# A change to a kernel

A Trainium2 kernel in raw Bass. Each change is traced through the code before it is run; then its result is given, and at the end why.

## The inputs

The reference program's inputs, by name, type and shape:

~~~text
x: float32 [1, 2048, 256]
ctx_1024: float32 [1, 1601, 256]
mask_BxSxS2_ik1: int32 [1, 2048, 1601]
L0_attn_W_in: float32 [256, 1024]
L0_attn_conv_w: float32 [512, 4]
L0_attn_conv_b: float32 [512]
L0_attn_W_x: float32 [512, 32]
L0_attn_W_dt: float32 [16, 512]
L0_attn_b_dt: float32 [512]
L0_attn_A_log: float32 [512, 16]
L0_attn_D: float32 [512]
L0_attn_W_out: float32 [512, 256]
L0_xattn_Wq: float32 [256, 256]
L0_xattn_bq: float32 [256]
L0_xattn_Wk: float32 [256, 256]
L0_xattn_bk: float32 [256]
L0_xattn_Wv: float32 [256, 256]
L0_xattn_bv: float32 [256]
L0_ffn_router_w: float32 [256, 16]
L0_ffn_router_bias: float32 [16]
L0_ffn_expert_gate_w: float32 [15, 256, 128]
L0_ffn_expert_up_w: float32 [15, 256, 128]
L0_ffn_expert_down_w: float32 [15, 128, 256]
L0_ffn_conv_w: float32 [128, 256, 3]
L0_ffn_shared_up_w: float32 [256, 128]
L0_ffn_shared_down_w: float32 [128, 256]
~~~

## The kernel

This version passes the check below. Parts that the changes do not touch are left out, as marked.

~~~python
import concourse.bass as bass
from concourse import mybir
from contextlib import ExitStack
F32 = mybir.dt.float32
F32R = mybir.dt.float32r
I32 = mybir.dt.int32
U32 = mybir.dt.uint32
ALU = mybir.AluOpType
ACT = mybir.ActivationFunctionType
AXX = mybir.AxisListType.X
ds = bass.ds
P = 128
BANK = 512
SEQ = 2048
DM = 256
KE = DM // P
NT = SEQ // P
EPS = 1e-5
DI = 512
KM = DI // P
NS = 16
NTAP = 4
CH = BANK
CHT = CH // P
NQ = SEQ // CH
QC = P // 32
NG = NS // QC
TILES = KM * NG * QC
STEPS = KM * NG
PE_LAST = 58
NB, NDA, NDT, NH = 8, 5, 5, 3
SHIFT = 20
PE_XNT, PE_X, PE_C = 1, (5, 6, 15, 17), (8, 12, 19, 23)
PE_PROJ, PE_Z, PE_XS, PE_BR, PE_V = (27, 28, 30, 31), (33, 34, 36, 37), 42, (45, 46, 49, 50), (52, 53, 58, 60)
ACT_NORM, ACT_XT, ACT_X, ACT_C, ACT_SILU = -2, 7, (11, 12, 21, 23), (16, 20, 27, 31), 33
ACT_Z, ACT_XS, ACT_BR, ACT_V, ACT_ZS = (39, 40, 42, 43), 49, (52, 53, 56, 57), (58, 60, 64, 66), 76
ACT_Z0, ACT_ZS0 = (2, 3, 5, 6), 12
DVE_MOM, DVE_RES, DVE_DT, DVE_NEXT = -18, (29, 30, 32, 33), (56, 58, 62, 64), 40
PREPS = 18
PE_PREP, ACT_PREP = [34 + 2 * n for n in range(PREPS)], [41 + 2 * n for n in range(PREPS)]
POOL_RSTD, POOL_U = -8, (65, 67, 71, 73)
SLOTS = range(-20, 80)
def front_time(q, k):
    return 4 + k * 3 // 5 if q == 1 else TILES * (q - 1) - SHIFT + k
def front_slots(t, first=1):
    return [(q, k) for q in range(first, NQ + 1) for k in SLOTS if front_time(q, k) == t and (q > 1 or k >= 0)]
SK = 1601
KC = (SK + P - 1) // P
SKP = KC * P
SKE = SK + SK % 2
NEG = -1.0e10
SCALE = 1.0 / 16.0
NE = 16
NX = NE - 1
FI = 128
KS = 3
NCH = SEQ // BANK
WE = 2 * KE * FI + DM
BF16 = mybir.dt.bfloat16
ROW = DM + 2
NTILE = 46
NPAIR = NTILE // 2
XT, YT = 4, 3
YB, HALF = 4, 2
AWAY = 1.0e6
STRIDE = SEQ + P
ZERO_AT = (3, 5, 7, 9)
FILLS = 1 + len(ZERO_AT)
LOGIT_STEP, RANK_STEP = 6, 8
ACT_EXPERTS, ACT_PADS = (9, 10, 11, 12, 13, 14), 7
def chain(eng, sem, base):
    n = [0]
    def link(ins):
        n[0] += 1
        ins.then_inc(sem, 1)
        eng.wait_ge(sem, base + n[0])
    return link, n
def scan_block(nc, x, w, x_res, shared, following, load_next, clear_next, make_pad, ident, power, ps):
    with ExitStack() as ctx:
        def sb(name, shape, dt=F32, stack=ctx):
            return stack.enter_context(nc.sbuf_tensor(name, shape, dt))
        def sem(name):
            return ctx.enter_context(nc.semaphore(name))
# ... lines 84 to 109 left out
        b_in = sb("b_in", [P, NB, CH])
        h = sb("h", [P, NH * QC, CH])
        dt, u = dt_u[:, :, 0, :], dt_u[:, :, 1, :]
        dt_rep, u_rep = rep[:, :, :, 0, :], rep[:, :, :, 1, :]
        psF = ps[:, 0:2 * BANK].rearrange("p (s n) -> p s n", s=2)
        psY = ps[:, 2 * BANK:3 * BANK]
        psA = ps[:, 3 * BANK:8 * BANK].rearrange("p (s n) -> p s n", s=NDA)
        psL = [psF[:, 0, 0:DM], psF[:, 1, 0:DM]] + [psA[:, t % NDA, 0:DM] for t in (TILES * NQ - 5, TILES * NQ - 4)]
        x_in, x_rest, s_win, s_small, s_zero, s_alog = sem("x_in"), sem("x_rest"), [sem("w_x_in"), sem("w_z_in")], sem("small_in"), sem("zeroed"), sem("alog_in")
        pick_ready, diag_ready = sem("pick_ready"), sem("diag_ready")
        s_conv, s_wout = sem("conv_in"), sem("w_out_in")
        ident_ok = sem("ident_ok")
        a_exp, consts_ready = sem("a_exp"), sem("consts_ready")
        dve_link, act_link = sem("dve_link"), sem("act_link")
        mv_ready, rstd_ready = sem("mv_ready"), sem("rstd_ready")
        shift_ready = sem("shift_ready")
        xn_ready, xnT_ps, xnT_ready = sem("xn_ready"), sem("xnT_ps"), sem("xnT_ready")
        x_ps, x_evac, c_ps, c_evac, z_ps, z_evac = sem("x_ps"), sem("x_evac"), sem("c_ps"), sem("c_evac"), sem("z_ps"), sem("z_evac")
        tap_done, conv_done, xc_ready, zs_ready = sem("tap_done"), sem("conv_done"), sem("xc_ready"), sem("zs_ready")
        xs_ps, xs_ready, br_ps, br_ready = sem("xs_ps"), sem("xs_ready"), sem("br_ps"), sem("br_ready")
        exp_v, neg_abs, v_ps, v_evac, sp_ready, dt_ready, u_ready = sem("exp_v"), sem("neg_abs_ready"), sem("v_ps"), sem("v_evac"), sem("sp_ready"), sem("dt_ready"), sem("u_ready")
        rep_in = [[sem(f"rep_in{i}_{j}") for j in range(QC)] for i in range(2)]
        b_ready, exp_ready, scanned = sem("b_ready"), sem("exp_ready"), sem("scanned")
        saved, skipped, summed, gated = sem("saved"), sem("skipped"), sem("summed"), sem("gated")
        proj_ps, x1_done = sem("proj_ps"), sem("x1_done")
        next_moments, next_pow, prep_ps, prep_done = sem("next_moments"), sem("next_pow"), sem("prep_ps"), sem("prep_done")
        C_COLS = [(k, a, min(a + BANK, SKP)) for a in range(0, SKP, BANK) for k in range(KE)]
        C_FIRST, QK, FOLD, V_FIRST = 1, 1 + len(C_COLS), 2 + len(C_COLS), 3 + len(C_COLS)
        rep_pool = sem("rep_pool")
        def rep_sem(n, j):
            return rep_pool if n == 0 and j == QC - 1 else rep_in[n % 2][j]
        def rep_count(n, j):
            return (n // 2 + (0 if j == QC - 1 and n % 2 == 0 and n else 1)) * QC * 16
        def spread(eng, n, j):
            for r in range(QC):
                eng.dma_start(rep[32 * r:32 * r + 32, n % 2, j, :, :],
                              dt_u[32 * j:32 * j + 32, n % NDT, :, :]).then_inc(rep_sem(n, j), 16)
        block = ctx.enter_context(nc.Block())
        @block.sync
        def _(sp_):
            xv = x[0].rearrange("(n p) d -> p n d", p=P)
            sp_.dma_start(x_res[:, 0:CHT, :], xv[:, 0:CHT, :]).then_inc(x_in, 16)
            sp_.dma_start(w_in[:, :, 0:DI], w["W_in"][:, 0:DI].rearrange("(k p) n -> p k n", p=P)).then_inc(s_win[0], 16)
            sp_.dma_start(conv_w[:, :, :], w["conv_w"].rearrange("(m p) k -> p m k", p=P)).then_inc(s_conv, 16)
            sp_.dma_start(conv_b[:, :], w["conv_b"].rearrange("(m p) -> p m", p=P), allow_slow_non_contiguous=True).then_inc(s_conv, 16)
            for q in range(QC):
                sp_.dma_start(a_log[32 * q:32 * q + 32, :, :],
                              w["A_log"].rearrange("(b p) n -> p b n", p=32)).then_inc(s_alog, 16)
            sp_.dma_start(d_skip[:, :], w["D"].rearrange("(m p) -> p m", p=P), allow_slow_non_contiguous=True).then_inc(s_small, 16)
            sp_.dma_start(w_x[:, :, :], w["W_x"].rearrange("(m p) n -> p m n", p=P)).then_inc(s_small, 16)
            sp_.wait_ge(s_zero, 1)
            for m in range(KM):
                sp_.dma_start(w_dt[32 * m:32 * m + NS, :], w["W_dt"]).then_inc(s_small, 16)
            sp_.dma_start(b_dt[:, :], w["b_dt"].rearrange("(m p) -> p m", p=P), allow_slow_non_contiguous=True).then_inc(s_small, 16)
            sp_.dma_start(w_in[:, :, DI:], w["W_in"][:, DI:].rearrange("(k p) n -> p k n", p=P)).then_inc(s_win[1], 16)
            sp_.dma_start(x_res[:, CHT:, :], xv[:, CHT:, :]).then_inc(x_rest, 16)
# ... lines 166 to 178 left out
        def _(pool):
# ... lines 180 to 182 left out
            pool.memset(eps[:, :], EPS)
            pool.memset(ident[:, :], 0.0).then_inc(ident_ok, 1)
            pool.wait_ge(ident_ok, 1)
            pool.affine_select(out=ident[:, :], in_=ident[:, :], compare_op=ALU.not_equal, fill=1.0, base=0,
                               pattern=[[-1, P]], channel_multiplier=1).then_inc(ident_ok, 1)
            def inverse_deviation(q):
                pool.wait_ge(mv_ready, q + 1)
                pool.wait_ge(xn_ready, q)
                pool.tensor_tensor(rstd[:, :], mv[:, :, 1], eps[:, :], ALU.add).then_inc(rstd_ready, 1)
                pool.wait_ge(rstd_ready, 2 * q + 1)
                pool.tensor_tensor(rstd[:, :], rstd[:, :], power[:, 0:CHT], ALU.pow).then_inc(rstd_ready, 1)
                if q >= 2:
                    pool.wait_ge(rstd_ready, 2 * (q + 1))
                    pool.tensor_tensor(shift[:, :], mv[:, :, 0], rstd[:, :], ALU.mult).then_inc(shift_ready, 1)
                    pool.wait_ge(shift_ready, 2 * q - 3)
                    pool.tensor_scalar(shift[:, :], shift[:, :], -1.0, None, ALU.mult).then_inc(shift_ready, 1)
# ... lines 199 to 213 left out
            for t in range(TILES * NQ):
# ... lines 215 to 228 left out
                for c, k in front_slots(t):
                    if k == POOL_RSTD and 2 <= c < NQ:
                        inverse_deviation(c)
                    if k in POOL_U and c < NQ:
                        i = KM * c + POOL_U.index(k)
                        pool.wait_ge(dt_ready, i + 1)
                        pool.tensor_tensor(u[:, i % NDT, :], dt[:, i % NDT, :], xc[c % 2][:, i % KM, :], ALU.mult).then_inc(u_ready, 1)
            pool.wait_ge(next_moments, 1)
            pool.tensor_tensor(next_rstd[:, 0:2], next_mv[:, 0:2, 1], eps[:, 0:2], ALU.add).then_inc(next_pow, 1)
            pool.wait_ge(next_pow, 1)
            pool.tensor_tensor(next_rstd[:, 0:2], next_rstd[:, 0:2], power[:, 0:2], ALU.pow)
        @block.scalar
        def _(act):
            link, _n = chain(act, act_link, 0)
            def evac_x(q, m):
                act.wait_ge(x_ps, KM * q + m + 1)
                act.activation(xp[:, m, NTAP - 1:], psF[:, m % 2, :], ACT.Copy).then_inc(x_evac, 1)
            def evac_z(q, m):
                if q >= 2:
                    act.wait_ge(proj_ps, CHT * (q - 1))
                act.wait_ge(z_ps, KM * q + m + 1)
                act.activation(zs[q % 2][:, m, :], psF[:, m % 2, :], ACT.Copy).then_inc(z_evac, 1)
            def evac_b(q, g):
                act.wait_ge(br_ps, NG * q + g + 1)
                if q >= 2:
                    act.wait_ge(b_ready, TILES * (q - 1))
                act.activation(b_rep[q % 2][:, g, :], psF[:, (g + 1) % 2, :], ACT.Copy).then_inc(br_ready, 1)
            def silu_z(q):
                act.wait_ge(z_evac, KM * (q + 1))
                act.activation(zs[q % 2][:, :, :], zs[q % 2][:, :, :], ACT.Silu).then_inc(zs_ready, 1)
                act.preload_act_table_set("natural_log_exp_and_others")
            def front(q, k):
# ... lines 261 to 267 left out
                if k == ACT_XT:
                    act.wait_ge(xnT_ps, q + 1)
                    act.wait_ge(z_ps, KM * q)
                    act.activation(xnT[:, :, :], psF, ACT.Copy).then_inc(xnT_ready, 1)
                    act.wait_ge(conv_done, KM)
                    act.wait_ge(c_ps, KM * (q - 1))
# ... lines 274 to 276 left out
                if k in ACT_C:
                    m = ACT_C.index(k)
                    act.wait_ge(c_ps, KM * (q - 1) + m + 1)
                    if q >= 2:
                        act.wait_ge(skipped, KM * (q - 1))
                    act.activation(xc[q % 2][:, m, :], psF[:, m % 2, :], ACT.Identity, bias=conv_b[:, m:m + 1]).then_inc(c_evac, 1)
                if k in ACT_Z:
                    evac_z(q, ACT_Z.index(k))
                if k == ACT_SILU:
                    act.wait_ge(c_evac, KM * q)
                    act.activation(xc[q % 2][:, :, :], xc[q % 2][:, :, :], ACT.Silu).then_inc(xc_ready, KM)
                    act.preload_act_table_set("natural_log_exp_and_others")
                if k == ACT_ZS:
                    silu_z(q)
                if k == ACT_XS:
                    act.wait_ge(xs_ps, q + 1)
                    act.wait_ge(br_ps, NG * q)
                    act.activation(xs[:, :], psF[:, 0, :], ACT.Copy).then_inc(xs_ready, 1)
                if k in ACT_V:
                    m = ACT_V.index(k)
                    n = KM * q + m
                    act.wait_ge(v_ps, n + 1)
                    act.activation(dt[:, n % NDT, :], psF[:, (m + 1) % 2, :], ACT.Abs, bias=b_dt[:, m:m + 1]).then_inc(v_evac, 1)
                    act.activation(psF[:, (m + 1) % 2, :], psF[:, (m + 1) % 2, :], ACT.Relu, bias=b_dt[:, m:m + 1])
                    act.wait_ge(v_evac, n + 1)
                    act.activation(dt[:, n % NDT, :], dt[:, n % NDT, :], ACT.Exp, scale=-1.0).then_inc(exp_v, 1)
                    act.wait_ge(exp_v, n + 1)
                    act.activation(dt[:, n % NDT, :], dt[:, n % NDT, :], ACT.Ln, bias=1.0).then_inc(sp_ready, 1)
                if k in ACT_BR:
                    evac_b(q, ACT_BR.index(k))
            def prepare(n):
                if n == 0:
                    act.wait_ge(proj_ps, CHT * (NQ - 1))
                    act.wait_ge(b_ready, TILES * (NQ - 1))
                act.wait_ge(prep_ps, n + 1)
                src = psF[:, n % 2, :]
                if n == 0:
                    dst = wvT[:, :, :].rearrange("p k n -> p (k n)")
                elif n < QK:
                    k, a, b = C_COLS[n - C_FIRST]
                    src, dst = src[:, 0:b - a], c_all[:, k, a:b]
                elif n == QK:
                    dst = wqk[:, :, :].rearrange("p k n -> p (k n)")
                elif n == FOLD:
                    src, dst = src[:, 0:1 + DM + KE], fold[:, 0:1 + DM + KE]
                else:
                    a = 2 * (n - V_FIRST)
                    b = min(a + 2, KC)
                    src, dst = src[:, 0:(b - a) * DM], v_all[:, a:b, :].rearrange("p c n -> p (c n)")
                act.activation(dst, src, ACT.Copy).then_inc(prep_done, 1)
            act.preload_act_table_set("natural_log_exp_and_others")
            act.wait_ge(xnT_ps, 1)
            act.activation(xnT[:, :, :], psF, ACT.Copy).then_inc(xnT_ready, 1)
            act.wait_ge(s_alog, 16 * QC)
            act.activation(a_log[:, :, :], a_log[:, :, :], ACT.Exp).then_inc(a_exp, 1)
# ... lines 332 to 340 left out
            act.wait_ge(xs_ps, 1)
            act.activation(xs[:, :], psF[:, 0, :], ACT.Copy).then_inc(xs_ready, 1)
            act.preload_act_table_set("natural_log_exp_and_others")
            for m in range(KM):
                act.wait_ge(neg_abs, m + 1)
                act.activation(u[:, m, :], u[:, m, :], ACT.Exp).then_inc(exp_v, 1)
                act.wait_ge(exp_v, m + 1)
                act.activation(u[:, m, :], u[:, m, :], ACT.Ln, bias=1.0).then_inc(sp_ready, 1)
                if m % 2:
                    evac_b(0, m - 1)
                    evac_b(0, m)
            act.wait_ge(consts_ready, 1)
            for t in range(TILES * NQ):
# ... lines 354 to 362 left out
                if t % QC == 0 and 0 <= e < STEPS * (NQ - 1):
                    act.activation(hlast[:, QC * (e % STEPS):QC * (e % STEPS) + QC],
                                   h[:, QC * (e % NH):QC * (e % NH) + QC, CH - 1], ACT.Copy).then_inc(saved, 1)
                if t in ACT_Z0:
                    evac_z(0, ACT_Z0.index(t))
# ... lines 368 to 375 left out
        def _(dve):
            link, _n = chain(dve, dve_link, 0)
            def moments(q):
                dve.wait_ge(x_in if q == 0 else x_rest, 16)
                dve.wait_ge(xn_ready, q)
                for t in range(CHT):
                    last = dve.bn_stats(stats[:, t, :], x_res[:, q * CHT + t, :])
                link(last)
                for t in range(CHT):
                    last = dve.bn_aggr(mv[:, t, :], stats[:, t, :])
                last.then_inc(mv_ready, 1)
            def normalize(q):
                dve.wait_ge(rstd_ready, 2 * (q + 1))
                dve.wait_ge(xnT_ps, q)
                for t in range(CHT):
                    last = dve.tensor_scalar(xn[:, t, :], x_res[:, q * CHT + t, :],
                                             mv[:, t, 0:1], rstd[:, t:t + 1], ALU.subtract, ALU.mult)
                last.then_inc(xn_ready, 1)
            def residual(t, out):
                row = x_res[:, t, :]
                dve.wait_ge(proj_ps, t + 1)
                dve.tensor_tensor(row, out, row, ALU.add).then_inc(x1_done, 1)
            def step_and_input(m):
                dve.wait_ge(sp_ready, m + 1)
                dve.scalar_tensor_tensor(dt[:, m, :], dt[:, m, :], 0.0, u[:, m, :], ALU.max, ALU.add).then_inc(dt_ready, 1)
                dve.wait_ge(dt_ready, m + 1)
                dve.tensor_tensor(u[:, m, :], dt[:, m, :], xc[0][:, m, :], ALU.mult).then_inc(u_ready, 1)
            def gate(n):
                q, m = n // KM, n % KM
                dve.wait_ge(summed, NG * (n + 1))
                dve.wait_ge(zs_ready, q + 1)
                dve.tensor_tensor(zs[q % 2][:, m, :], psY, zs[q % 2][:, m, :], ALU.mult).then_inc(gated, 1)
# ... lines 408 to 431 left out
            for m in range(KM):
                dve.wait_ge(v_ps, m + 1)
                dve.tensor_scalar(dt[:, m, :], psF[:, (m + 1) % 2, :], b_dt[:, m:m + 1], None, ALU.add).then_inc(v_evac, 1)
                dve.wait_ge(v_evac, m + 1)
                dve.scalar_tensor_tensor(u[:, m, :], dt[:, m, :], -1.0, dt[:, m, :], ALU.mult, ALU.min).then_inc(neg_abs, 1)
                if m % 2:
                    step_and_input(m - 1)
                    step_and_input(m)
            normalize(1)
            for t in range(TILES * NQ):
                q, k, s, j = t // TILES, t % TILES, t // QC, t % QC
                if j == 0 and s >= NH:
                    dve.wait_ge(summed, s - NH + 1)
                    if s - NH < STEPS * (NQ - 1):
                        dve.wait_ge(saved, s - NH + 1)
                dve.wait_ge(b_ready, t + 1)
                dve.wait_ge(exp_ready, t + 1)
                dve.tensor_tensor_scan(h[:, QC * (s % NH) + j, :], psA[:, t % NDA, :], b_in[:, t % NB, :],
                                       hlast[:, k:k + 1], ALU.mult, ALU.add).then_inc(scanned, 1)
                if t % 16 == 2 and t > 16:
                    gate(t // 16 - 1)
                for c, f in front_slots(t, 2):
                    if f in DVE_RES:
                        i = DVE_RES.index(f)
                        residual(CHT * (c - 2) + i, psF[:, i % 2, 0:DM])
                    if f == DVE_MOM and c < NQ:
                        moments(c)
                for c, f in front_slots(t):
                    if f in DVE_DT and c < NQ:
                        i = DVE_DT.index(f)
                        d = dt[:, (KM * c + i) % NDT, :]
                        dve.wait_ge(sp_ready, KM * c + i + 1)
                        dve.tensor_tensor(d, psF[:, (i + 1) % 2, :], d, ALU.add).then_inc(dt_ready, 1)
                if q == NQ - 1 and k == DVE_NEXT:
                    dve.wait_ge(x1_done, NT - CHT)
                    for i in range(2):
                        last = dve.bn_stats(next_stats[:, i, :], x_res[:, i, :])
                    link(last)
                    for i in range(2):
                        last = dve.bn_aggr(next_mv[:, i, :], next_stats[:, i, :])
                    last.then_inc(next_moments, 1)
            gate(KM * NQ - 1)
            for t in range(CHT):
                residual(CHT * (NQ - 1) + t, psL[t])
        @block.tensor
        def _(pe):
            def normal(q):
                pe.wait_ge(xn_ready, q + 1)
                for t in range(CHT):
                    for n in range(KE):
                        last = pe.transpose(psF[:, n, t * P:(t + 1) * P], xn[:, t, n * P:(n + 1) * P], ident[:, :])
                last.then_inc(xnT_ps, 1)
            def w_in_product(m, part):
                for n in range(KE):
                    last = pe.matmul(psF[:, m % 2, :], w_in[:, n, part * DI + m * P:part * DI + (m + 1) * P], xnT[:, n, :],
                                     start=(n == 0), stop=(n == KE - 1))
                return last
            def x_part(q, m):
                pe.wait_ge(xnT_ready, q + 1)
                if m >= 2 and q:
                    pe.wait_ge(c_evac, KM * (q - 1) + m - 1)
                elif m >= 2:
                    pe.wait_ge(x_evac, m - 1)
                w_in_product(m, 0).then_inc(x_ps, 1)
            def convolve(q, m):
                pe.wait_ge(x_evac, KM * q + m + 1)
                for n in range(NTAP):
                    last = pe.matmul(psF[:, m % 2, :], conv_d[:, m, n, :], xp[:, m, n:n + CH], start=(n == 0), stop=(n == NTAP - 1))
                last.then_inc(c_ps, 1)
            def project(q, t):
                pe.wait_ge(gated, KM * (q + 1))
                pe.wait_ge(s_wout, 16)
                for m in range(KM):
                    last = pe.matmul(psF[:, t % 2, 0:DM], zs[q % 2][:, m, t * P:(t + 1) * P], w_out[:, m, :],
                                     start=(m == 0), stop=(m == KM - 1))
                last.then_inc(proj_ps, 1)
            def last_project(t, blocks):
                for m in blocks:
                    last = pe.matmul(psL[t], zs[(NQ - 1) % 2][:, m, t * P:(t + 1) * P], w_out[:, m, :],
                                     start=(m == 0), stop=(m == KM - 1))
                return last
            def small_product(q):
                pe.wait_ge(xc_ready, KM * (q + 1))
                for m in range(KM):
                    last = pe.matmul(psF[32 * m:32 * m + 32, 0, :], w_x[:, m, :], xc[q % 2][:, m, :],
                                     start=True, stop=True)
                last.then_inc(xs_ps, 1)
            def step_size(q, m):
                pe.wait_ge(xs_ready, q + 1)
                if m >= 2 and q:
                    pe.wait_ge(dt_ready, KM * q + m - 1)
                elif q:
                    pe.wait_ge(br_ready, NG * q + m + 3)
                pe.matmul(psF[:, (m + 1) % 2, :], w_dt[:, m * P:(m + 1) * P], xs[:, :], start=True, stop=True).then_inc(v_ps, 1)
            def spread_b(q, g):
                if g >= 2 and q:
                    pe.wait_ge(br_ready, NG * q + g - 1)
                pe.matmul(psF[:, (g + 1) % 2, :], pick_b[:, QC * g:QC * g + QC, :].rearrange("p n d -> p (n d)"), xs[:, :],
                          start=True, stop=True).then_inc(br_ps, 1)
            def front(q, k):
                if k in PE_PROJ and q >= 2:
                    t = PE_PROJ.index(k)
                    if q == NQ:
                        pe.wait_ge(dt_ready, KM * NQ)
                    elif t < 2:
                        pe.wait_ge(c_evac, KM * (q - 1) + 3 + t)
                    if t >= 2:
                        pe.wait_ge(x1_done, CHT * (q - 2) + t - 1)
                    project(q - 2, t)
                if q == NQ:
                    if k in PE_PREP:
                        prepare(PE_PREP.index(k))
                    return
                if k == PE_XNT:
                    pe.wait_ge(dt_ready, KM * q)
                    pe.wait_ge(z_evac, KM * q)
                    normal(q)
                if k in PE_X:
                    x_part(q, PE_X.index(k))
                if k in PE_C:
                    if q == 1:
                        pe.wait_ge(diag_ready, 1)
                    convolve(q, PE_C.index(k))
                if k in PE_Z:
                    m = PE_Z.index(k)
                    if m >= 2:
                        pe.wait_ge(z_evac, KM * q + m - 1)
                    elif q >= 2:
                        pe.wait_ge(x1_done, CHT * (q - 2) + 3 + m)
                    else:
                        pe.wait_ge(c_evac, 3 + m)
                    w_in_product(m, 1).then_inc(z_ps, 1)
                if k == PE_XS:
                    pe.wait_ge(z_evac, KM * q + 3)
                    small_product(q)
                if k in PE_V:
                    step_size(q, PE_V.index(k))
                if k in PE_BR:
                    if k == PE_BR[0]:
                        pe.wait_ge(xs_ready, q + 1)
                        pe.wait_ge(z_evac, KM * q + 4)
                    spread_b(q, PE_BR.index(k))
            def prepare(n):
                if n == 0:
                    pe.wait_ge(x1_done, CHT * (NQ - 1))
                    pe.wait_ge(w_here, 48)
                if n >= 2:
                    pe.wait_ge(prep_done, n - 1)
                out = psF[:, n % 2, :]
                if n == 0:
                    for k in range(KE):
                        for a in range(KE):
                            last = pe.transpose(out[:, k * DM + a * P:k * DM + (a + 1) * P], w_raw[:, 2, a, k * P:(k + 1) * P], ident[:, :])
                elif n < QK:
                    if n == C_FIRST:
                        pe.wait_ge(c_here, 32)
                    k, a, b = C_COLS[n - C_FIRST]
                    for c in range(a // P, b // P):
                        last = pe.transpose(out[:, c * P - a:(c + 1) * P - a], c_raw[:, c, k * P:(k + 1) * P], ident[:, :])
                elif n == QK:
                    for k in range(KE):
                        for a in range(KE):
                            last = pe.matmul(out[:, k * DM:(k + 1) * DM], w_raw[:, 0, a, k * P:(k + 1) * P], w_raw[:, 1, a, :],
                                             start=(a == 0), stop=(a == KE - 1))
                elif n == FOLD:
                    pe.wait_ge(b_here, 48)
                    for a in range(KE):
                        pe.matmul(out[:, 0:DM], bk[:, a:a + 1].to_broadcast([P, P]), w_raw[:, 0, a, :], start=(a == 0), stop=(a == KE - 1))
                    for a in range(KE):
                        pe.matmul(out[:, DM:DM + 1], bk[:, a:a + 1].to_broadcast([P, P]), bq[:, a:a + 1], start=(a == 0), stop=(a == KE - 1))
                    for m in range(KE):
                        for a in range(KE):
                            last = pe.matmul(out[:, DM + 1 + m:DM + 2 + m], w_raw[:, 1, a, m * P:(m + 1) * P], bq[:, a:a + 1],
                                             start=(a == 0), stop=(a == KE - 1))
                else:
                    if n == V_FIRST:
                        pe.wait_ge(prep_done, QK)
                    a = 2 * (n - V_FIRST)
                    for c in range(a, min(a + 2, KC)):
                        for k in range(KE):
                            last = pe.matmul(out[:, (c - a) * DM:(c - a + 1) * DM], c_all[:, k, c * P:(c + 1) * P], wvT[:, k, :],
                                             start=(k == 0), stop=(k == KE - 1))
                last.then_inc(prep_ps, 1)
            def add_states(s):
                n, g = s // NG, s % NG
                if g == 0:
                    if n:
                        pe.wait_ge(gated, n)
                    pe.matmul(psY, skip_d[:, n % KM, :], xc[n // KM % 2][:, n % KM, :], start=True, stop=False).then_inc(skipped, 1)
                pe.wait_ge(scanned, QC * (s + 1))
                for j in range(QC):
                    last = pe.matmul(psY[32 * j:32 * j + 32, :], pick[:, :], h[:, QC * (s % NH) + j, :],
                                     start=False, stop=(g == NG - 1))
                last.then_inc(summed, 1)
# ... lines 626 to 653 left out
            for t in range(TILES * NQ):
# ... lines 655 to 659 left out
                if q == NQ - 1 and k == PE_LAST:
                    pe.wait_ge(x1_done, CHT * q)
                    pe.wait_ge(prep_done, PREPS)
                    pe.wait_ge(gated, KM * q + KM - 1)
# ... lines 664 to 670 left out
            for i in range(CHT):
                last_project(i, (KM - 1,)).then_inc(proj_ps, 1)
def attend_and_route(nc, ins, w, x_res, stats, keep, shared, late, tail_bufs, loaded, ident, scratch, ps, out):
    GRP = [(g * 4, min(g * 4 + 4, KC)) for g in range((KC + 3) // 4)]
    NGRP = len(GRP)
    SPLIT = [(0, 2 * BANK), (2 * BANK, SK)]
    KCOL = [(a * P, min(b * P, SKP)) for a, b in GRP]
    SCOL = [(n * BANK, min((n + 1) * BANK, SKE)) for n in range(NGRP)]
    with ExitStack() as ctx:
        def sb(name, shape, dt=F32, stack=ctx):
            return stack.enter_context(nc.sbuf_tensor(name, shape, dt))
        def sem(name):
            return ctx.enter_context(nc.semaphore(name))
# ... lines 684 to 757 left out
        def on(i, d):
            return 0 <= i + d < NT
        def chunk_at(i, after):
            c, r = divmod(i - after, CHT)
            return c if r == 0 and 0 <= c < NCH - 1 else None
        yv = y_dram.rearrange("(t p k) d -> p t (k d)", p=P, k=2)
        def load_y(eng, h):
            if h >= YB:
                eng.wait_ge(o_ready, HALF * (h - YB + 1))
            eng.dma_start(yb[:, h % YB, :, :], yv[:, HALF * h:HALF * (h + 1), :]).then_inc(yb_in[h % YB], 16)
        def store(eng, h):
            eng.wait_ge(o_ready, HALF * (h + 1))
            eng.dma_start(out[0, h * HALF * P:(h + 1) * HALF * P, :].rearrange("(n p) d -> p n d", p=P),
                          x_res[:, HALF * h:HALF * (h + 1), :]).then_inc(stored, 16)
        def load_expert(eng, e):
            n = KE * FI
            both = w_all[:, e, 0:2 * n].rearrange("p (k o n) -> p o k n", k=KE, o=2)
            for i, name in enumerate(("expert_gate_w", "expert_up_w")):
                eng.dma_start(both[:, i, :, :], w[name][e, :, :].rearrange("(k p) n -> p k n", p=P)).then_inc(w_exp_in, 16)
            eng.dma_start(w_all[:, e, 2 * n:], w["expert_down_w"][e, :, :]).then_inc(w_exp_in, 16)
        def write_pad(eng, e):
            row = eng.value_load(pad_row[0:1, e:e + 1], min_val=0, max_val=NX * STRIDE - P)
            eng.dma_start(xs_dram[ds(row, P), :], pad[:, :]).then_inc(pads_in, 16)
# ... lines 781 to 783 left out
            def load_mask(i):
                if on(i, 0):
                    if i >= 2:
                        sp_.wait_ge(masked, 2 * (i - 1))
                    sp_.dma_start(mask_sb[:, i % 2, :], mask[0, ds(i * P, P), :]).then_inc(mask_in[i % 2], 16)
# ... lines 789 to 823 left out
        def _(pool):
# ... lines 825 to 835 left out
            pool.iota(xn3[:, :, DM:DM + 1].rearrange("p t a -> p (t a)"), pattern=[[2 * P, NT]], base=0, channel_multiplier=2,
                      allow_small_or_imprecise_dtypes=True).then_inc(consts_made, 1)
            pool.wait_ge(b_in, 48)
            for par in range(2):
                pool.memset(pr[:, par, SK:], 0.0).then_inc(pad_zero, 1)
            def scatter(c, r):
                pool.wait_ge(pos_ready, c + 1)
                for k in range(2):
                    t = CHT * c + r
                    pool.indirect_dma_start(xs_dram[:, :], bass.IndirectOffsetOnAxis(ap=pos[:, t, k:k + 1], axis=0), xn3[:, t, :], None,
                                            bounds_check=NX * STRIDE - 1, oob_is_err=False).then_inc(rows_in, 16)
            def step(i):
                if on(i, 0):
                    if i >= 1:
                        pool.wait_ge(exp_done, i)
                    pool.wait_ge(xn2_ready, i + 1)
                    pool.tensor_tensor(x_res[:, i, :], x_res[:, i, :], bv[:, :], ALU.add).then_inc(bv_added, 1)
                if on(i, 1):
                    pool.memset(sc[:, (i + 1) % 2, :], NEG / SCALE).then_inc(filled, 1)
                if on(i, -2):
                    par = i % 2
                    pool.wait_ge(mv3, i - 1)
                    pool.tensor_tensor(rstd3s[:, par:par + 1], mv3s[:, par, 1:2], eps[:, :], ALU.add).then_inc(rstd3, 1)
                    pool.wait_ge(rstd3, 2 * (i - 2) + 1)
                    pool.tensor_tensor(rstd3s[:, par:par + 1], rstd3s[:, par:par + 1], powers[:, 0:1], ALU.pow).then_inc(rstd3, 1)
                if on(i, 3) and i >= -1:
                    pool.wait_ge(mv2, i + 2)
                    pool.tensor_tensor(rstd[:, i + 3:i + 4], mv[:, i + 3, 1:2], eps[:, :], ALU.add).then_inc(rstd2, 1)
                    pool.wait_ge(rstd2, 2 * (i + 2))
                    pool.tensor_tensor(rstd[:, i + 3:i + 4], rstd[:, i + 3:i + 4], powers[:, 0:1], ALU.pow).then_inc(rstd2, 1)
# ... lines 866 to 873 left out
            for s in range(NPAIR):
                pool.wait_ge(yt_ready, s + 1)
                pool.wait_ge(yrow_ready, s + 1)
                for a in range(2):
                    pool.indirect_dma_start(y_dram[:, :], bass.IndirectOffsetOnAxis(ap=yrow[:, 2 * s + a:2 * s + a + 1], axis=0),
                                            yt[:, s % YT, a, :], None,
                                            bounds_check=2 * SEQ - 1, oob_is_err=False).then_inc(y_out[s % YT], 16)
        @block.scalar
        def _(act):
            def p_high(i, first, last):
                if on(i, -1):
                    for g in range(first, last):
                        a, b = GRP[g]
                        act.wait_ge(pt_ps, NGRP * (i - 1) + g + 1)
                        act.activation(p_hi[:, (i - 1) % 2, a:b, :], psP[g % 2][:, 0:(b - a) * P], ACT.Copy).then_inc(pthi_ready, 1)
            def x3_copy(t):
                act.wait_ge(x3_ps, t + 1)
                act.activation(x3[:, :, ds(t * P + KS - 1, P)], psA[:, 0:KE * P].rearrange("p (k n) -> p k n", k=KE),
                               ACT.Copy).then_inc(x3_ready, 1)
            def route_exp(c):
                act.wait_ge(ex_in, c + 1)
                act.activation(ex[:, :, :], ex[:, :, :], ACT.Exp).then_inc(ex_out, 1)
            def step(i):
# ... lines 897 to 902 left out
                if on(i, 1):
                    act.wait_ge(xq_ps, i + 2)
                    act.activation(xqT[:, :, :], psA[:, 0:KE * P].rearrange("p (k n) -> p k n", k=KE), ACT.Copy).then_inc(xq_ready, 1)
                    act.wait_ge(q_ps, i + 2)
                    if i >= 1:
# ... lines 908 to 912 left out
                    act.wait_ge(q_ready, i + 2)
                    act.activation(q_hi[:, (i + 1) % 2, :, :], q[:, (i + 1) % 2, :, :], ACT.Copy).then_inc(qhi_ready, 1)
                if on(i, 0):
                    par = i % 2
# ... lines 917 to 935 left out
            def context_high(g):
                a, b = KCOL[g]
                act.activation(c_hi[:, :, a:b], c_all[:, :, a:b], ACT.Copy).then_inc(chi_ready, 1)
            context_high(0)
            step(-1)
            for g in range(1, NGRP):
                context_high(g)
            for a, b in GRP:
                act.activation(v_hi[:, a:b, :], v_all[:, a:b, :], ACT.Copy).then_inc(vhi_ready, 1)
            for i in range(NT + 2):
                step(i)
            def silu(c):
                act.wait_ge(gate_ps, c + 1)
                if c >= 2:
                    act.wait_ge(t1_ready, c - 1)
                act.activation(sg[:, c % 2, :], bank[c % 2], ACT.Silu).then_inc(sg_ready, 1)
# ... lines 952 to 964 left out
            def tile_step(s):
                if s < NPAIR:
                    act.wait_ge(xT_ps, s + 1)
                    if s >= 2:
                        act.wait_ge(gu_ps, s - 1)
                    act.activation(xT[:, s % 2, :], psX[s % 2], ACT.Copy).then_inc(xT_ready, 1)
                if 0 <= s - 1 < NPAIR:
                    i = s - 1
# ... lines 973 to 976 left out
                if 0 <= s - 3 < NPAIR:
# ... lines 978 to 981 left out
                    if i >= YT:
                        act.wait_ge(y_out[i % YT], 32 * (i // YT))
                    act.activation(yt[:, i % YT, :, :], psY[i % 2].rearrange("p (a n) -> p a n", a=2), ACT.Copy).then_inc(yt_ready, 1)
            for s in range(NPAIR + 3):
                tile_step(s)
# ... lines 987 to 997 left out
            def moments(t):
                dve.bn_stats(stats2[:, t % 2, :], x_res[:, t, :]).then_inc(dve_link, 1)
                dve.wait_ge(dve_link, 2 * t - 3)
                dve.bn_aggr(mv[:, t, :], stats2[:, t % 2, :]).then_inc(mv2, 1)
            x2_link = xn3_ready
            def p_low(i, first, last):
                if on(i, -1):
                    for g in range(first, last):
                        a, b = GRP[g]
                        dve.wait_ge(pthi_ready, NGRP * (i - 1) + g + 1)
                        dve.tensor_tensor(p_lo[:, (i - 1) % 2, a:b, :], psP[g % 2][:, 0:(b - a) * P],
                                          p_hi[:, (i - 1) % 2, a:b, :].bitcast(F32), ALU.subtract).then_inc(ptlo_ready, 1)
            def route_logits(c):
                dve.wait_ge(lg_ps, c + 1)
                if c == 0:
                    dve.wait_ge(r_in, 32)
                dve.tensor_tensor(lg[:, :, :], psR[:, 0:CHT * NE].rearrange("p (t e) -> p t e", t=CHT),
                                  r_b[:, :].unsqueeze(1).to_broadcast([P, CHT, NE]), ALU.add).then_inc(lg_read, 1)
                dve.wait_ge(lg_read, c + 1)
# ... lines 1017 to 1048 left out
            def route_rank(c):
                dve.wait_ge(rank_ps, c + 1)
                link(dve.tensor_tensor(val[:, :, :], psR[:, 0:CHT * NE].rearrange("p (t e) -> p t e", t=CHT),
                                       base[:, :].unsqueeze(1).to_broadcast([P, CHT, NE]), ALU.add))
                dve.tensor_tensor(base[:, :], psR[:, CHT * NE:(CHT + 1) * NE], base[:, :], ALU.add).then_inc(rank_read, 1)
                dve.wait_ge(rank_read, c + 1)
            def route_rows(c):
                for k in range(2):
                    last = dve.tensor_tensor(hot[:, :, k, :], hot[:, :, k, :], val[:, :, :], ALU.mult)
                link(last)
                link(dve.reduce_sum(posf[:, :, :], hot[:, :, :, :], AXX))
                dve.tensor_copy(pos[:, CHT * c:CHT * (c + 1), :], posf[:, :, :]).then_inc(pos_ready, 1)
# ... lines 1061 to 1074 left out
            def conv_copy(k):
                dve.wait_ge(cv_ps, k + 1)
                dve.tensor_copy(cv[:, :, k, :], cv_src[k]).then_inc(cv_ready, 1)
# ... lines 1078 to 1142 left out
            def context_low(g):
                a, b = KCOL[g]
                dve.wait_ge(chi_ready, g + 1)
                if g == NGRP - 1:
                    dve.tensor_copy(c_end[:, :, :], c_all[:, :, SCOL[-1][0]:SCOL[-1][1]]).then_inc(clo_ready, 1)
                    dve.wait_ge(clo_ready, NGRP)
                dve.tensor_tensor(c_lo[:, :, a:b], c_all[:, :, a:b], c_hi[:, :, a:b].bitcast(F32), ALU.subtract).then_inc(clo_ready, 1)
# ... lines 1150 to 1159 left out
            def gated(c):
                dve.wait_ge(up_ps, c + 1)
                dve.wait_ge(sg_ready, c + 1)
                if c >= 2:
                    dve.wait_ge(down_ps, c - 1)
                dve.tensor_tensor(t1[:, c % 2, :], sg[:, c % 2, :], bank[2 + c % 2], ALU.mult).then_inc(t1_ready, 1)
            def shared_add(c):
                dve.wait_ge(down_ps, c + 1)
                for r in range(2):
                    rows = x_res[:, CHT * c + 2 * r:CHT * c + 2 * r + 2, :]
                    last = dve.tensor_tensor(rows, bank[6 + r].rearrange("p (n d) -> p n d", n=2), rows, ALU.add)
                last.then_inc(shared_added, 1)
# ... lines 1172 to 1186 left out
            def same(t):
                last = dve.scalar_tensor_tensor(x_res[:, t, :], xn3[:, t, 0:DM], w_same[:, t:t + 1], x_res[:, t, :],
                                                ALU.mult, ALU.add)
                if t == NT - 1:
                    link(last)
# ... lines 1192 to 1229 left out
            def products(out, stat, mov, first, last):
                for n, (a, b) in enumerate(((0, 0), (0, 1), (1, 0))):
                    mm = pe.matmul(out, stat[a], mov[b], start=first and n == 0, stop=last and n == 2)
                return mm
# ... lines 1234 to 1268 left out
            def x3_transposed(t):
                pe.wait_ge(xn3_ready, 3 * (t + 1))
                if t >= 1:
                    pe.wait_ge(x3_ready, t)
                for k in range(KE):
                    last = pe.transpose(psA[:, k * P:(k + 1) * P], xn3[:, t, k * P:(k + 1) * P], ident[:, :])
                last.then_inc(x3_ps, 1)
            def logits(c):
                pe.wait_ge(x3_ready, CHT * (c + 1))
                if c == 0:
                    pe.wait_ge(r_in, 32)
                for t in range(CHT):
                    cols = slice(KS - 1 + (CHT * c + t) * P, KS - 1 + (CHT * c + t + 1) * P)
                    parts = list(range(KE))
                    for n_, k in enumerate(parts):
                        last = pe.matmul(psR[:, t * NE:(t + 1) * NE], x3[:, k, cols], r_w_raw[:, k, :],
                                         start=(n_ == 0), stop=(n_ == len(parts) - 1))
                last.then_inc(lg_ps, 1)
            def ranks(c):
                if c == 0:
                    pe.wait_ge(consts_made, 2)
                pe.wait_ge(many_ready, c + 1)
                rank = psR[:, 0:(CHT + 1) * NE]
                pe.matmul(rank[:, 0:CHT * NE], lower[:, :], many[:, :, :].rearrange("p t e -> p (t e)"), start=True, stop=False, skip_group_check=True)
                for t in range(CHT):
                    last = pe.matmul(rank[:, (t + 1) * NE:].rearrange("p (t e) -> p t e", e=NE), ones_b[:, :],
                                     many[:, t:t + 1, :].to_broadcast([P, CHT - t, NE]), start=False, stop=(t == CHT - 1), skip_group_check=True)
                last.then_inc(rank_ps, 1)
            def conv_transposed():
                pe.wait_ge(shared_in, 48)
                for k in range(KE):
                    for tap in range(KS):
                        last = pe.transpose(cv_src[k][:, tap, :], cv_raw[:, k * P:(k + 1) * P, tap], ident[:, :])
                    last.then_inc(cv_ps, 1)
# ... lines 1303 to 1350 left out
            def gate(c):
                todo = [(tap, k) for tap in range(KS) for k in range(KE)]
                if c >= 2:
                    pe.wait_ge(sg_ready, c - 1)
                for n_, (tap, k) in enumerate(todo):
                    cols = slice(c * BANK + tap, (c + 1) * BANK + tap)
                    last = pe.matmul(bank[c % 2], cv[:, tap, k, :], x3[:, k, cols], start=(n_ == 0), stop=(n_ == len(todo) - 1))
                last.then_inc(gate_ps, 1)
            def up(c):
                if c >= 2:
                    pe.wait_ge(t1_ready, c - 1)
                for k in range(KE):
                    cols = slice(KS - 1 + c * BANK, KS - 1 + (c + 1) * BANK)
                    last = pe.matmul(bank[2 + c % 2], sh_raw[:, k * FI:(k + 1) * FI], x3[:, k, cols], start=(k == 0), stop=(k == KE - 1))
                last.then_inc(up_ps, 1)
            def down(c):
                pe.wait_ge(t1_ready, c + 1)
                if c:
                    pe.wait_ge(shared_added, c)
                for t in range(CHT):
                    rows = slice(t * P, (t + 1) * P)
                    last = pe.matmul(bank[6 + t // 2][:, t % 2 * DM:(t % 2 + 1) * DM], t1[:, c % 2, rows], sh_raw[:, KE * FI:], start=True, stop=True)
                last.then_inc(down_ps, 1)
# ... lines 1374 to 1393 left out
            def expert(j):
                return pe.value_load(tab_e[0:1, j:j + 1], min_val=0, max_val=NX - 1)
# ... lines 1396 to 1445 left out
def decoder_layer(nc, ins, out):
    def part(prefix):
        return {k[len(prefix):]: v for k, v in ins.items() if k.startswith(prefix)}
    w_attn, w_xattn, w_ffn = part("L0_attn_"), part("L0_xattn_"), part("L0_ffn_")
    context = ins["ctx_1024"]
    with ExitStack() as keep:
        def sb(name, shape, dt=F32, stack=keep):
            return stack.enter_context(nc.sbuf_tensor(name, shape, dt))
        def sem(name):
            return keep.enter_context(nc.semaphore(name))
        x_res = sb("x_res", [P, NT, DM])
        ident = sb("ident", [P, P])
        power = sb("power", [P, CHT])
        mv2, rstd2 = sb("attn_mv", [P, NT, 2]), sb("attn_rstd", [P, NT])
        ps = keep.enter_context(nc.psum_tensor("ps", [P, 8 * BANK], F32))
# ... lines 1461 to 1486 left out
        def clear_context(pool):
            pool.memset(c_raw[:, KC - 1, :], 0.0).then_inc(c_zero, 1)
        def load_context(sp_):
            for n, name in enumerate(("Wq", "Wk", "Wv")):
                sp_.dma_start(w_qkv_raw[:, n, :, :], w_xattn[name].rearrange("(k p) e -> p k e", p=P)).then_inc(w_qkv_in, 16)
            sp_.wait_ge(c_zero, 1)
            sp_.dma_start(c_raw[:, 0:KC - 1, :], context[0, 0:(KC - 1) * P, :].rearrange("(n p) d -> p n d", p=P)).then_inc(c_in, 16)
            sp_.dma_start(c_raw[0:SK - (KC - 1) * P, KC - 1, :], context[0, (KC - 1) * P:, :]).then_inc(c_in, 16)
            for t, name in ((bq, "bq"), (bk, "bk")):
                sp_.dma_start(t[:, :], w_xattn[name].rearrange("(k p) -> p k", p=P), allow_slow_non_contiguous=True).then_inc(b_in, 16)
            sp_.dma_start(bv[:, :], w_xattn["bv"].rearrange("(a n) -> a n", a=1).to_broadcast([P, DM])).then_inc(b_in, 16)
        xs_dram = nc.dram_tensor("rows_by_expert", (NX * STRIDE + P, ROW), F32).ap()
        y_dram = nc.dram_tensor("rows_by_token", (2 * SEQ, DM), F32).ap()
        pad_made, r_in = sem("pad_made"), sem("r_in")
        def make_pad(pool):
            pool.memset(pad[:, 0:DM], 0.0)
            pool.memset(pad[:, DM:DM + 1], AWAY)
            pool.memset(pad[:, DM + 1:ROW], -1.0).then_inc(pad_made, 1)
        def load_router(sp_):
            sp_.dma_start(r_w[:, :, :], w_ffn["router_w"].rearrange("(k p) n -> p k n", p=P)).then_inc(r_in, 16)
            sp_.dma_start(r_b[:, :], w_ffn["router_bias"].rearrange("(a n) -> a n", a=1).to_broadcast([P, NE])).then_inc(r_in, 16)
        def load_next(sp_):
            load_context(sp_)
            load_router(sp_)
# ... lines 1511 to 1523 left out
def kernel(**inputs):
# ... lines 1525 to 1530 left out
    for name, value in inputs.items():
        a = _np.ascontiguousarray(value)
        arrays[f"in_{name}_dram"] = a
        ins[name] = nc.dram_tensor(f"in_{name}_dram", a.shape, _mybir.dt.from_np(a.dtype), kind="ExternalInput").ap()
    out = nc.dram_tensor("out_0_dram", (1, SEQ, DM), F32, kind="ExternalOutput").ap()
# ... lines 1536 to 1539 left out
~~~

## The check

Each version is built for the chip and then run in the instruction-level simulator with its race detector on. The run must end, and the outputs must be finite and agree with the reference within bounds. A version can fail by a data race, a semaphore race, a deadlock, NaN or inf, wrong values, a read of memory that it has not written, or a refusal by the build. The simulator fills memory that was never written with NaN and refuses most reads of bytes that still belong to an earlier tile.

## Change 1, to the kernel above

~~~diff
--- before.py
+++ after.py
@@ -31,14 +31,16 @@
 NB, NDA, NDT, NH = 8, 5, 5, 3
 SHIFT = 20
 PE_XNT, PE_X, PE_C = 1, (5, 6, 15, 17), (8, 12, 19, 23)
-PE_PROJ, PE_Z, PE_XS, PE_BR, PE_V = (27, 28, 30, 31), (33, 34, 36, 37), 42, (45, 46, 49, 50), (52, 53, 58, 60)
+PE_PROJ, PE_Z, PE_XS, PE_BR, PE_V = (27, 28, 30, 31), (33, 34, 36, 37), 42, (45, 46, 49, 50), (52, 53, 60, 62)
+PE_SUM = (56, 58, 65, 67)
 ACT_NORM, ACT_XT, ACT_X, ACT_C, ACT_SILU = -2, 7, (11, 12, 21, 23), (16, 20, 27, 31), 33
-ACT_Z, ACT_XS, ACT_BR, ACT_V, ACT_ZS = (39, 40, 42, 43), 49, (52, 53, 56, 57), (58, 60, 64, 66), 76
+ACT_Z, ACT_XS, ACT_BR, ACT_V, ACT_ZS = (39, 40, 42, 43), 49, (52, 53, 56, 57), (58, 60, 67, 69), 76
+ACT_DT = (62, 64, 71, 73)
 ACT_Z0, ACT_ZS0 = (2, 3, 5, 6), 12
-DVE_MOM, DVE_RES, DVE_DT, DVE_NEXT = -18, (29, 30, 32, 33), (56, 58, 62, 64), 40
+DVE_MOM, DVE_RES, DVE_NEXT = -18, (29, 30, 32, 33), 40
 PREPS = 18
 PE_PREP, ACT_PREP = [34 + 2 * n for n in range(PREPS)], [41 + 2 * n for n in range(PREPS)]
-POOL_RSTD, POOL_U = -8, (65, 67, 71, 73)
+POOL_RSTD, POOL_U = -8, (67, 69, 76, 78)
 SLOTS = range(-20, 80)
 def front_time(q, k):
     return 4 + k * 3 // 5 if q == 1 else TILES * (q - 1) - SHIFT + k
@@ -131,7 +133,7 @@
         rep_in = [[sem(f"rep_in{i}_{j}") for j in range(QC)] for i in range(2)]
         b_ready, exp_ready, scanned = sem("b_ready"), sem("exp_ready"), sem("scanned")
         saved, skipped, summed, gated = sem("saved"), sem("skipped"), sem("summed"), sem("gated")
-        proj_ps, x1_done = sem("proj_ps"), sem("x1_done")
+        proj_ps, x1_done, dt_ps = sem("proj_ps"), sem("x1_done"), sem("dt_ps")
         next_moments, next_pow, prep_ps, prep_done = sem("next_moments"), sem("next_pow"), sem("prep_ps"), sem("prep_done")
         C_COLS = [(k, a, min(a + BANK, SKP)) for a in range(0, SKP, BANK) for k in range(KE)]
         C_FIRST, QK, FOLD, V_FIRST = 1, 1 + len(C_COLS), 2 + len(C_COLS), 3 + len(C_COLS)
@@ -302,6 +304,11 @@
                     act.activation(dt[:, n % NDT, :], dt[:, n % NDT, :], ACT.Exp, scale=-1.0).then_inc(exp_v, 1)
                     act.wait_ge(exp_v, n + 1)
                     act.activation(dt[:, n % NDT, :], dt[:, n % NDT, :], ACT.Ln, bias=1.0).then_inc(sp_ready, 1)
+                if k in ACT_DT:
+                    m = ACT_DT.index(k)
+                    n = KM * q + m
+                    act.wait_ge(dt_ps, n - KM + 1)
+                    act.activation(dt[:, n % NDT, :], psF[:, (m + 1) % 2, :], ACT.Copy).then_inc(dt_ready, 1)
                 if k in ACT_BR:
                     evac_b(q, ACT_BR.index(k))
             def prepare(n):
@@ -456,12 +463,6 @@
                         residual(CHT * (c - 2) + i, psF[:, i % 2, 0:DM])
                     if f == DVE_MOM and c < NQ:
                         moments(c)
-                for c, f in front_slots(t):
-                    if f in DVE_DT and c < NQ:
-                        i = DVE_DT.index(f)
-                        d = dt[:, (KM * c + i) % NDT, :]
-                        dve.wait_ge(sp_ready, KM * c + i + 1)
-                        dve.tensor_tensor(d, psF[:, (i + 1) % 2, :], d, ALU.add).then_inc(dt_ready, 1)
                 if q == NQ - 1 and k == DVE_NEXT:
                     dve.wait_ge(x1_done, NT - CHT)
                     for i in range(2):
@@ -566,6 +567,12 @@
                     small_product(q)
                 if k in PE_V:
                     step_size(q, PE_V.index(k))
+                if k in PE_SUM:
+                    m = PE_SUM.index(k)
+                    n = KM * q + m
+                    pe.wait_ge(sp_ready, n + 1)
+                    pe.matmul(psF[:, (m + 1) % 2, :], ident[:, :], dt[:, n % NDT, :], start=False, stop=True,
+                              skip_group_check=True).then_inc(dt_ps, 1)
                 if k in PE_BR:
                     if k == PE_BR[0]:
                         pe.wait_ge(xs_ready, q + 1)
~~~

### Trace

**Step 1. The diff, hunk by hunk.**
- Slot constants: `PE_V` goes from (52, 53, 58, 60) to (52, 53, 60, 62). `PE_SUM = (56, 58, 65, 67)` is new. `ACT_V` becomes (58, 60, 67, 69), and `ACT_DT = (62, 64, 71, 73)` is new. `DVE_DT` is removed, and `POOL_U` becomes (67, 69, 76, 78).
- A new semaphore `dt_ps`.
- ScalarE `front`: a wait on `dt_ps`, then a Copy from `psF[:, (m + 1) % 2, :]` to `dt[:, n % NDT, :]`, incrementing `dt_ready`.
- VectorE loop: the add of `psF` into `dt`, with its wait on `sp_ready` and its increment of `dt_ready`, is gone.
- TensorE `front`: a wait on `sp_ready`, then an identity matmul of `dt` with `start=False` into the same `psF` bank, incrementing `dt_ps`.

**Step 2. Does the new matmul add to the Relu result?**
`step_size` writes the bank with `start=True` over 128 partitions and 512 columns. ScalarE then overwrites it with Relu(v + b). The Trainium skill's PSUM page says ScalarE writes neither set nor clear the written bits, and that a matmul without the first flag accumulates onto engine-written data where the bit is set. The bits were set by `step_size` on every column of the bank. Between slots 52 and 62 for m=0 nothing else in the printed TensorE lines writes bank 1, because the last `spread_b` is at slot 50. The sum is therefore relu + ln(1 + exp(-|v|)), which is softplus as before. The seed is safe here because the bits are known to be set.

**Step 3. Operand legality and counts.**
The stationary operand is `ident` in SBUF and the moving operand is one `dt` row of 512 elements in SBUF. The output is one bank. `ident` already serves the transposes. ScalarE reads PSUM and writes SBUF, which is allowed.
For q=1, m=0, n=4: the ACT wait is `dt_ps` >= n - KM + 1 = 1, which is the first increment, since `PE_SUM` runs only for q >= 1. For q=3, m=3, n=15 it is 12, the last. The counts agree.

**Step 4. Are Relu, matmul and Copy ordered?**
Relu carries no increment. Exp and Ln follow it on ScalarE, whose queue is strict FIFO, and `sp_ready` is on Ln. TensorE waits `sp_ready` >= n + 1. The removed VectorE read relied on that same signal for the Relu bytes; what differs now is a TensorE write to that bank, started after Ln completes. The Copy waits on `dt_ps`, so it comes after the matmul has both read `dt` and written the bank. `step_size(q, 2)` waits `dt_ready` >= KM*q + 1, now the Copy out of bank 1, so reuse of bank 1 is closed by `pe.wait_ge(dt_ready, KM * q + m - 1)`. For m=3 the same line requires the second Copy, out of bank 0.

**Step 5. Two producers of `dt_ready`.**
VectorE gives increments 1 to 4 in `step_and_input` and ScalarE gives 5 onward. Before the first ScalarE one, TensorE passed `pe.wait_ge(dt_ready, KM * q)` with q=1, which needs 4. The Copy depends on TensorE work after that wait, so the increments are ordered.

**Step 6. Does TensorE wait too far ahead of ScalarE within one chunk?**
TensorE 56 needs `sp_ready` from ACT 58, 58 needs 60, 65 needs 67 and 67 needs 69. `PE_V` 60 needs `ACT_DT` 62, and 62 needs 64. All are 2 slots ahead. Older pairs already use 3: `PE_BR` 49 needs `ACT_BR` 52. The ACT loop's own waits at lines 354 to 362 are left out, so its lead is not computed. Nothing within a chunk forms a cycle in the printed lines.

**Step 7. Do the later slots collide with the next chunk?**
TILES = KM * NG * QC = 4 * 4 * 4 = 64. For q >= 2, time = 64(q-1) - 20 + k. For q=1, time = 4 + k*3//5.
The first TensorE act of the next chunk is `PE_XNT` = 1, with `pe.wait_ge(dt_ready, KM * q)`: it needs all four steps of the previous chunk, since `normal(q)` overwrites both `psF` banks.

Chunk 1 into chunk 2:
- `PE_SUM` 65 is at 4 + 39 = 43, and 67 is at 4 + 40 = 44.
- `ACT_DT` 73 is at 4 + 43 = 47.
- `front(2, 1)` is at 64 - 20 + 1 = 45 and needs `dt_ready` >= 8.
- TensorE has already issued its fourth sum at 44, so it waits for ScalarE at 47, two tiles ahead. This boundary has no cycle through TensorE.

**Step 8. The same boundary for chunk 2 into chunk 3.**
- `PE_V` 60 is at 44 + 60 = 104, and 62 is at 106.
- `PE_SUM[2]` = 65 is at 44 + 65 = 109.
- `PE_SUM[3]` = 67 is at 44 + 67 = 111.
- `front(3, 1)` is at 128 - 20 + 1 = 109.

At 109, `front_slots` lists (2, 65) before (3, 1), as it loops over q first. TensorE issues the sum for m=2, n=10. It then enters `front(3, PE_XNT)` and waits `dt_ready` >= KM * 3 = 12.
The twelfth increment is n=11: the ACT Copy at slot 73, which first waits `dt_ps` >= 11 - 4 + 1 = 8. The eighth `dt_ps` increment is `PE_SUM[3]` of chunk 2, at 111, behind the blocked wait in the same TensorE instruction stream.

**Step 9. Can anything else break that loop?**
Could another increment supply the twelfth? The printed increments of `dt_ready` are four in `step_and_input` and one per `ACT_DT` slot. The VectorE block that had supplied it without a TensorE sum, at slot 64 (time 108), is removed. Could the left-out TensorE loop lines change the order? A uniform lead on t moves 109 and 111 together. Only separate call sites for slots of one `front` would reorder them, and both branches sit in that one function. Before the change the last TensorE slot of this group was 60, at time 104, so the wait at 109 had no TensorE work of its chunk still ahead of it.

**Step 10. Remaining places.**
`POOL_U` 76 and 78 of chunk 2 fall at 120 and 122. They wait `dt_ready` >= i + 1, so they read finished rows; i=11 would never be released. Chunk 3 into the projection at q == NQ waits `dt_ready` >= 16 at slot 27 of chunk 4, time 199, after `PE_SUM` 67 of chunk 3 at 175, so it adds no cycle.

**Step 11. Weighing.**
The arithmetic, the written bits and the bank ordering close. The chunk boundary does not: TensorE at tile 109 waits for a ScalarE Copy that needs a TensorE matmul placed at tile 111. This holds on every schedule, as it follows from one engine's program order. Chunks 0 and 1 show no earlier fault in the printed lines. The forecast is that the run stops in a deadlock in the scan block.

Verdict before the run: it deadlocks (chance of passing: 3 in 100).

### Result

The version deadlocked.

~~~text
DeadlockException: Deadlock detected!
simulate(): machine quiescent with 6 timeline(s) still parked — deadlock:
  Core 0: PE waits for ACT, ACT waits for PE.
  Core 0: PE is stuck at I-3330 (EventSemaphore, just before kernel.py:483): dt_ready (Sem147) is 11 and must be >= 12. ACT I-1353 (Activation, kernel.py:311) would add 1, but comes 8 instructions after I-1341, where ACT is stuck; 4 more instructions would add to it.
  Core 0: ACT is stuck at I-1341 (EventSemaphore, just before kernel.py:273): xnT_ps (Sem126) is 3 and must be >= 4. PE I-3338 (Matmult, kernel.py:483) would add 1, but comes 8 instructions after I-3330, where PE is stuck.
  Core 0: DVE is stuck at I-2362 (EventSemaphore, just before kernel.py:414): summed (Sem162) is 27 and must be >= 28. PE I-3345 (Matmult, kernel.py:630) would add 1, but comes 13 instructions after I-3330, where PE is stuck; 36 more instructions would add to it.
  Core 0: SP is stuck at I-236 (EventSemaphore, just before kernel.py:147): exp_ready (Sem158) is 116 and must be >= 128. ACT I-1348 (Activation, kernel.py:367) would add 1, but comes 5 instructions after I-1341, where ACT is stuck; 139 more instructions would add to it.
  Core 0: PL is stuck at I-606 (TensorTensor, kernel.py:237): dt_ready (Sem147) is 11 and must be >= 12. ACT I-1353 (Activation, kernel.py:311) would add 1, but comes 8 instructions after I-1341, where ACT is stuck; 4 more instructions would add to it.
~~~

## Trying a fix

Step 8 found it: `dt_ready` 11 of 12 holds TensorE at tile 109. ScalarE shows a second half: slot 73 is tile 117, behind `xnT_ps` >= 4 at tile 115. The last sum must reach slot 65 and the last Copy slot 71, where the older chunk comes first.

~~~diff
--- before.py
+++ after.py
@@ -33,8 +33,8 @@
 PE_XNT, PE_X, PE_C = 1, (5, 6, 15, 17), (8, 12, 19, 23)
 PE_PROJ, PE_Z, PE_XS, PE_BR, PE_V = (27, 28, 30, 31), (33, 34, 36, 37), 42, (45, 46, 49, 50), (52, 53, 60, 62)
-PE_SUM = (56, 58, 65, 67)
+PE_SUM = (56, 58, 64, 65)
 ACT_NORM, ACT_XT, ACT_X, ACT_C, ACT_SILU = -2, 7, (11, 12, 21, 23), (16, 20, 27, 31), 33
 ACT_Z, ACT_XS, ACT_BR, ACT_V, ACT_ZS = (39, 40, 42, 43), 49, (52, 53, 56, 57), (58, 60, 67, 69), 76
-ACT_DT = (62, 64, 71, 73)
+ACT_DT = (62, 64, 70, 71)
 ACT_Z0, ACT_ZS0 = (2, 3, 5, 6), 12
 DVE_MOM, DVE_RES, DVE_NEXT = -18, (29, 30, 32, 33), 40
~~~

At tile 109 the fourth sum now precedes `normal(3)`, and at tile 115 the fourth Copy precedes the `xnT_ps` wait, so both halves close. TensorE then waits up to 6 tiles ahead of ScalarE; the scan needs `summed` 28 only at tile 114's gate, after that tile's scan, and ScalarE's exponent at 115 likely needs scans only up to 110. Left-out loop waits and the seeded accumulation in the simulator remain the risks. Chance of passing: 84 in 100.

The patched version passed the check.

The pass confirms that both orders now close: the fourth sum stands at tile 109 before `normal(3)`, and the fourth Copy at 115 before the `xnT_ps` wait. It cures the fault and keeps the whole change, with no added wait. No slot is left over at either tie, which rests on the older chunk coming first. The loop lines that call `front` on TensorE and ScalarE are left out, so the order at the ties is inferred from `front_slots`, in line with the message and the pass. Neither moved tuple was tested alone, and the patched version was not run on a chip.

## Why change 1 failed

The rule comes from the code: each engine runs its own instruction stream in order. A wait that depends on a chunk's last `dt_ready` increment, directly or through another engine, must not precede, in either stream, the work that leads to that increment. Before the change, VectorE made that increment at slot 64, tile 108, with no TensorE sum needed. A chip would hang too, since the same semaphore waits can never be met.

The trace in hindsight. The forecast was right. Step 8 decided it.

Step 2 is false in "Between slots 52 and 62 for m=0 nothing else in the printed TensorE lines writes bank 1": `step_size` for m=2, at slot 60, writes bank 1. The span that matters for the written bits ends at the sum in slot 56.

Step 8 gives a true cycle but misses the one reported on ScalarE, which parks on `xnT_ps` at 115 and does not reach the `dt_ps` wait at 117. Moving only the sum earlier would still lock (not run).

Step 6 left the ScalarE lead uncomputed, as loop lines are left out. The patched version's pass supports steps 2 to 5 in the simulator, apart from that sentence of step 2; it does not show the ordering on a chip.

To carry over. When a stage of a software pipeline moves to other engines and its slots grow later, convert the last slots of one chunk and the first of the next to loop times, and compare them on every engine that waits. Here both the TensorE and the ScalarE order had to be right.
